# A change to a kernel

A Trainium2 kernel in Tile for eight cores. Each change is traced through the code before it is run; then its result is given, and at the end why.

## The inputs

From the reference program:

~~~python
kernel_name = 'mk_seq_preln_d2_jaxref_r8_324883'
~~~

The reference program's inputs, by name, type and shape, before any split over the cores:

~~~text
L0_attn_x: bfloat16 [2, 1024, 256]
L0_attn_W_attn: bfloat16 [256, 768]
L0_attn_W_proj: bfloat16 [256, 256]
L0_attn_lambda_q1: bfloat16 [256]
L0_attn_lambda_k1: bfloat16 [256]
L0_attn_lambda_q2: bfloat16 [256]
L0_attn_lambda_k2: bfloat16 [256]
L0_ffn_W_syn: bfloat16 [1024, 256]
L0_ffn_b_syn: bfloat16 [1024]
L0_ffn_W_out: bfloat16 [256, 1024]
L0_ffn_b_out: bfloat16 [256]
L0_ffn_gamma: bfloat16 [256]
L0_ffn_beta: bfloat16 [256]
L1_attn_Wq: bfloat16 [256, 2048]
L1_attn_Wk: bfloat16 [256, 2048]
L1_attn_Wv: bfloat16 [256, 2048]
L1_attn_Wo: bfloat16 [2048, 256]
L1_attn_bo: bfloat16 [256]
L1_ffn_w1: bfloat16 [256, 256]
L1_ffn_w3: bfloat16 [256, 256]
L1_ffn_w2: bfloat16 [256, 256]
L1_ffn_wr: bfloat16 [8, 256]
~~~

## The kernel

This version passes the check below.

~~~python
import ml_dtypes
import numpy as np
import concourse.bass as bass
import concourse.tile as tile
from concourse import mybir
BF = mybir.dt.bfloat16
F32 = mybir.dt.float32
ALU = mybir.AluOpType
ACT = mybir.ActivationFunctionType
AX = mybir.AxisListType
LAM_INIT = 0.2
EPS = 1e-5
AIM = 93.5
GAIN3 = 0.6
ZAIM = 1.33
DENS = 1024 * 0.1647
GROUP = [list(range(8))]
def input_shard_spec():
    return {"L0_attn_x": ("core_a", None, None)}
def _consts():
    ident = np.eye(128, dtype=np.float32)
    sel = np.zeros((2, 2, 2, 128, 128), np.float32)
    for p in range(2):
        for a in range(2):
            for g in range(2):
                for d in range(8):
                    qr = g * 64 + (2 * p + a) * 8 + d
                    kr = 32 + qr
                    e = 64 * a + g * 8 + d
                    sel[0, p, 0, qr, e] = 1
                    sel[0, p, 1, qr, e + 16] = 1
                    sel[0, p, 0, qr, e + 48] = 1
                    sel[1, p, 0, kr, e] = 1
                    sel[1, p, 0, kr, e + 16] = 1
                    sel[1, p, 1, kr, e + 48] = 1
    mats = [ident] + [sel[q, p, l] for q in range(2) for p in range(2) for l in range(2)]
    bfc = np.concatenate(mats, axis=1).astype(ml_dtypes.bfloat16)
    sc = 8 ** -0.5
    hs = np.zeros((64, 16, 128), np.float32)
    for e in range(128):
        for hp in range(16):
            hs[2 * hp + e // 64, hp, e] = 1
            hs[32 + 2 * hp + e // 64, hp, e] = 1
    hs = np.concatenate([hs[:, 0:8], hs[:, 8:16]], axis=0).reshape(128, 1024).astype(ml_dtypes.bfloat16)
    f = np.zeros((128, 3 + 128 + 17), np.float32)
    f[0:32, 0] = sc
    f[32:64, 0] = 1.0
    f[96:128, 0] = 1.0
    f[64:96, 1] = -sc
    for r in (32, 33, 96, 97):
        f[r, 2] = 1.0
    f[:, 3:131] = ident
    f[:, 131:148] = np.arange(17)
    bm = np.zeros((8, 128, 2), np.float32)
    for r in range(8):
        bm[r, :, r // 4] = 1.0 - LAM_INIT
    return bfc, f, bm, hs
def kernel(tc, ins, outs):
    nc = tc.nc
    out = outs[0]
    x = ins["L0_attn_x"]
    bfc_np, fc_np, bm_np, hs_np = _consts()
    hs_d = nc.inline_tensor(hs_np, name="hsel")
    bfc_d = nc.inline_tensor(bfc_np, name="bfc")
    fc_d = nc.inline_tensor(fc_np, name="fcc")
    bm_d = nc.inline_tensor(bm_np, name="bmask")
    PE, V, S, G = nc.tensor, nc.vector, nc.scalar, nc.gpsimd
    pid_v = nc.vector.partition_id()
    b4_v = nc.vector.snap((pid_v // 4) * 4)
    with tc.sbuf_pool(name="sb", bufs=1) as sb, tc.sbuf_pool(name="wk", bufs=2) as wk, \
            tc.psum_pool(name="ps", bufs=2) as ps:
        def ps_s(dt=F32, w=1024):
            return ps.tile([128, w], dt, name="s", tag="s", bufs=2)
        def ps_t(dt=F32, w=512):
            return ps.tile([128, w], dt, name="t", tag="t", bufs=3)
        def ps_o(dt=F32, w=512):
            return ps.tile([128, w], dt, name="o", tag="o", bufs=1)
        def ps_m(dt=F32, w=512):
            return ps.tile([128, w], dt, name="m", tag="t", bufs=3)
        ET = mybir.EngineType
        man = tc.manual_schedule(engines={ET.PE, ET.Activation, ET.DVE, ET.Pool, ET.SP})
        man.__enter__()
        S.preload_act_table_set("natural_log_exp_and_others")
        xb = sb.tile([128, 8, 256], BF, name="xb", tag="J4")
        idb = sb.tile([128, 128], BF, name="idb")
        for h in range(2):
            nc.sync.dma_start(out=xb[:, 4 * h:4 * h + 4, :],
                              in_=x[0, 512 * h:512 * h + 512, :].rearrange("(t p) e -> p t e", p=128))
            if h == 0:
                nc.sync.dma_start(out=idb[:], in_=bfc_d[:, 0:128])
        cb = sb.tile([128, bfc_np.shape[1]], BF, name="cb")
        fc = sb.tile([128, fc_np.shape[1]], F32, name="fc")
        lamv = sb.tile([128, 4, 2], BF, name="lamv")
        for i, n in enumerate(("q1", "k1", "q2", "k2")):
            G.dma_start(out=lamv[:, i, :], in_=ins["L0_attn_lambda_" + n].rearrange("(p c) -> p c", c=2))
        nc.sync.dma_start(out=fc[:], in_=fc_d[:])
        pid_a = nc.scalar.partition_id()
        j_a = nc.scalar.snap(pid_a % 4)
        wst = sb.tile([128, 2, 192], BF, name="wst")
        wa = ins["L0_attn_W_attn"].rearrange("(k p) n -> p k n", p=128)
        for k in range(2):
            nc.scalar.dma_start(out=wst[:, k, 0:128].rearrange("p (g c) -> p g c", g=4),
                                in_=wa[:, k, 0:512].rearrange("p (g c) -> p g c", g=4)[:, :, bass.ds(j_a * 32, 32)])
        nc.scalar.dma_start(out=wst[:, :, 128:192], in_=wa[:, :, bass.ds(j_a * 64 + 512, 64)])
        pid_s = nc.sync.partition_id()
        j_s = nc.sync.snap(pid_s % 4)
        nc.sync.dma_start(out=cb[:], in_=bfc_d[:])
        wsw = sb.tile([128, 4096], BF, name="wsw", tag="W8")
        wsyn = wsw[:, 0:2048].rearrange("p (t d) -> p t d", t=8)
        wout = wsw[:, 2048:4096].rearrange("p (t d) -> p t d", t=2)
        nc.sync.dma_start(out=wsyn, in_=ins["L0_ffn_W_syn"].rearrange("(t p) d -> p t d", p=128))
        nc.sync.dma_start(out=wout, in_=ins["L0_ffn_W_out"].rearrange("(t p) d -> p t d", p=128))
        bm = sb.tile([128, 2], F32, name="bm")
        nc.sync.dma_start(out=bm[:], in_=bm_d[bass.ds(pid_s, 1)].rearrange("o p c -> (o p) c"))
        xo = sb.tile([128, 2, 256], BF, name="xo")
        nc.sync.dma_start(out=xo[:], in_=x[0, bass.ds(j_s * 256, 256), :].rearrange("(t p) e -> p t e", p=128))
        wpj = sb.tile([128, 2, 256], BF, name="wpj")
        nc.sync.dma_start(out=wpj[:], in_=ins["L0_attn_W_proj"].rearrange("(k p) n -> p k n", p=128))
        bs8 = sb.tile([128, 8], BF, name="bs8")
        nc.sync.dma_start(out=bs8[:], in_=ins["L0_ffn_b_syn"].rearrange("(p c) -> p c", c=8))
        bsr = sb.tile([64, 1024], BF, name="bsr")
        G.memset(bsr[:], 0.0)
        for r in (0, 32):
            nc.sync.dma_start(out=bsr[r:r + 1, :], in_=ins["L0_ffn_b_syn"].rearrange("(o c) -> o c", o=1))
        w132 = sb.tile([128, 3, 2, 256], BF, name="w132")
        for i, n in enumerate(("w1", "w3", "w2")):
            nc.sync.dma_start(out=w132[:, i], in_=ins["L1_ffn_" + n].rearrange("(t p) d -> p t d", p=128))
        wr = sb.tile([8, 256], BF, name="wr")
        nc.sync.dma_start(out=wr[:], in_=ins["L1_ffn_wr"][:])
        vecs = sb.tile([128, 4, 256], BF, name="vecs")
        for i, n in enumerate(("L0_ffn_b_out", "L0_ffn_gamma", "L0_ffn_beta", "L1_attn_bo")):
            nc.sync.dma_start(out=vecs[:, i, :], in_=ins[n][:].partition_broadcast(128))
        wqkv = sb.tile([128, 3, 2, 2048], BF, name="wqkv")
        for i, n in enumerate(("Wk", "Wv", "Wq")):
            nc.sync.dma_start(out=wqkv[:, i], in_=ins["L1_attn_" + n].rearrange("(k p) n -> p k n", p=128))
        hsel = sb.tile([128, 1024], BF, name="hsel")
        nc.sync.dma_start(out=hsel[:], in_=hs_d[:])
        wo = sb.tile([128, 16, 256], BF, name="wo")
        nc.sync.dma_start(out=wo[:], in_=ins["L1_attn_Wo"].rearrange("(k p) n -> p k n", p=128))
        ident = idb[:]
        def sel(q, p, l):
            o = 128 * (1 + q * 4 + p * 2 + l)
            return cb[:, o:o + 128]
        identf = fc[:, 3:131]
        onesm = sb.tile([128, 128], BF, name="onesm")
        V.memset(onesm[:], 1.0 / 256)
        onesf = sb.tile([128, 128], F32, name="onesf")
        V.memset(onesf[:], 1.0)
        epst = sb.tile([128, 1], F32, name="epst")
        V.memset(epst[:], EPS)
        onesb5 = onesm[:].unsqueeze(1).to_broadcast([128, 4, 128])
        def busy(n):
            wp = ps_t()
            for i in range(n):
                PE.matmul(wp[:].rearrange("p (a b) -> p a b", a=4), onesm[:], onesb5, start=True, stop=True)
        busy(6)
        zt, qbz = [], []
        for i in range(2):
            z_ = sb.tile([128, 2, 2, 64], BF, name=f"ztile{i}")
            G.memset(z_[:], 0.0)
            zt.append(z_)
            b_ = sb.tile([128, 2, 128], BF, name=f"qbz{i}")
            qbz.append(b_)
        kvbd = [sb.tile([128, 8, 128], BF, name=f"kvbd{c}") for c in range(2)]
        ksb = sb.tile([128, 16, 2], BF, name="ksb")
        onesb = sb.tile([128, 1], BF, name="onesb")
        G.memset(onesb[:], 1.0)
        vaug = sb.tile([128, 8, 4, 17], BF, name="vaug")
        G.memset(vaug[:, :, :, 16:17], 1.0)
        xT = sb.tile([128, 2, 1024], BF, name="xT", tag="E4")
        st = sb.tile([128, 8, 6], F32, name="st")
        mv = sb.tile([128, 8, 2], F32, name="mv")
        r8 = sb.tile([128, 8], F32, name="r8")
        mps = ps_o()
        wc = sb.tile([128, 2, 192], F32, name="wc")
        whi = sb.tile([128, 2, 192], BF, name="whi")
        wlo = sb.tile([128, 2, 192], BF, name="wlo")
        tps = []
        for hf in range(2):
            tp = ps_t(BF, 1024)
            tps.append(tp)
            for t in range(4):
                for k in range(2):
                    PE.transpose(tp[:, (k * 4 + t) * 128:(k * 4 + t + 1) * 128],
                                 xb[:, 4 * hf + t, k * 128:(k + 1) * 128], ident)
        for k in range(2):
            PE.matmul(mps[:, 0:192], onesm[:], wst[:, k, :], start=k == 0, stop=k == 1)
        def stats(t):
            V.bn_stats(st[:, t, :], xb[:, t, :])
        def r_half(h):
            S.activation(r8[:, 4 * h:4 * h + 4], mv[:, 4 * h:4 * h + 4, 1], ACT.Ln, bias=epst[:])
            S.activation(r8[:, 4 * h:4 * h + 4], r8[:, 4 * h:4 * h + 4], ACT.Exp, scale=-0.5)
        def xT_half(h):
            S.copy(xT[:, :, h * 512:(h + 1) * 512], tps[h][:].rearrange("p (k q) -> p k q", k=2))
        lp = wk.tile([128, 2, 2], F32, name="lp")
        G.tensor_tensor(lp[:], lamv[:, 0:4:2, :], lamv[:, 1:4:2, :], ALU.mult)
        lr = wk.tile([128, 2], F32, name="lr")
        G.tensor_tensor(lr[:], lp[:, :, 0], lp[:, :, 1], ALU.add)
        lps = ps_t()
        PE.matmul(lps[:, 0:2], onesf[:], lr[:], start=True, stop=True)
        le = wk.tile([128, 2], F32, name="le")
        lam = wk.tile([128, 1], F32, name="lam")
        svec = sb.tile([128, 1], F32, name="svec")
        rbp = [ps_t() for h in range(2)]
        qk = [ps_s() for h in range(2)]
        def qk_mm(h):
            for n, (w, k) in enumerate(((whi, 0), (whi, 1), (wlo, 0), (wlo, 1))):
                PE.matmul(qk[h][:, 0:512], w[:, k, 0:128], xT[:, k, h * 512:(h + 1) * 512],
                          start=n == 0, stop=n == 3)
        def rb_mm(h):
            for t in range(4):
                PE.matmul(rbp[h][:, t * 128:(t + 1) * 128], r8[:, 4 * h + t:4 * h + t + 1].to_broadcast([128, 128]),
                          identf, start=True, stop=True)
        for t in range(4):
            stats(t)
        for t in range(4):
            V.bn_aggr(mv[:, t, :], st[:, t, :])
        xT_half(0)
        r_half(0)
        S.activation(le[:], lps[:, 0:2], ACT.Exp)
        G.tensor_tensor(lam[:], le[:, 0:1], le[:, 1:2], ALU.subtract)
        G.tensor_scalar(lam[:], lam[:], LAM_INIT, None, ALU.add)
        G.tensor_tensor(svec[:], fc[:, 1:2], lam[:], ALU.mult)
        G.tensor_tensor(svec[:], svec[:], fc[:, 0:1], ALU.add)
        for t in range(4, 7):
            stats(t)
        for k in range(2):
            V.tensor_tensor(wc[:, k, :], wst[:, k, :], mps[:, 0:192], ALU.subtract)
        V.tensor_copy(whi[:], wc[:])
        V.tensor_tensor(wlo[:], wc[:], whi[:], ALU.subtract)
        stats(7)
        for t in range(4, 8):
            V.bn_aggr(mv[:, t, :], st[:, t, :])
        rb_mm(0)
        qk_mm(0)
        rb = sb.tile([128, 1024], F32, name="rb", tag="B4")
        qkf = sb.tile([128, 1024], F32, name="qkf", tag="C4")
        qhi = sb.tile([128, 1024], BF, name="qhi", tag="Q2a")
        qlo = sb.tile([128, 1024], BF, name="qlo", tag="Q2b")
        def hs(h):
            return slice(h * 512, (h + 1) * 512)
        xT_half(1)
        S.activation(rb[:, hs(0)], rbp[0][:], ACT.Copy, scale=svec[:])
        V.tensor_tensor(qkf[:, hs(0)], qk[0][:, 0:512], rb[:, hs(0)], ALU.mult)
        r_half(1)
        S.copy(qhi[:, hs(0)], qkf[:, hs(0)])
        qk_mm(1)
        V.tensor_tensor(qlo[:, hs(0)], qkf[:, hs(0)], qhi[:, hs(0)], ALU.subtract)
        rb_mm(1)
        S.activation(rb[:, hs(1)], rbp[1][:], ACT.Copy, scale=svec[:])
        qa = [sb.tile([128, 1024], BF, name=f"qa{p}") for p in range(2)]
        ka = [sb.tile([128, 1024], BF, name=f"ka{p}") for p in range(2)]
        def expand(which, p, h, eng):
            dst = (qa, ka)[which][p]
            hs = slice(h * 512, (h + 1) * 512)
            e = ps_t()
            PE.matmul(e[:], sel(which, p, 0), qhi[:, hs], start=True, stop=False)
            PE.matmul(e[:], sel(which, p, 1), qlo[:, hs], start=False, stop=True)
            if eng is V:
                V.tensor_scalar(dst[:, hs], e[:], fc[:, 2:3] if which == 1 else 0.0, None, ALU.add)
            elif which == 1:
                S.activation(dst[:, hs], e[:], ACT.Identity, bias=fc[:, 2:3])
            else:
                S.copy(dst[:, hs], e[:])
        def v_proj():
            vps = ps_t()
            for t in range(8):
                for k in range(2):
                    PE.matmul(vps[:, t * 64:(t + 1) * 64], xT[:, k, t * 128:(t + 1) * 128], whi[:, k, 128:192],
                              start=k == 0, stop=k == 1)
            V.tensor_tensor(vaug[:, :, :, 0:16], vps[:].rearrange("p (t h d) -> p t h d", t=8, h=4),
                            r8[:].unsqueeze(2).unsqueeze(3).to_broadcast([128, 8, 4, 16]), ALU.mult)
        absum = sb.tile([128, 2], F32, name="absum")
        junk = sb.tile([128, 2048], BF, name="junk", tag="J4")
        sca = sb.tile([128, 2], F32, name="sca")
        thr = sb.tile([128, 2], F32, name="thr")
        nthr = sb.tile([128, 2], F32, name="nthr")
        tern = sb.tile([128, 4096], BF, name="tern", tag="T8")
        tsyn = tern[:, 0:2048]
        tout = tern[:, 2048:4096]
        ta = sb.tile([128, 2048], BF, name="ta", tag="D4")
        tb = sb.tile([128, 2048], BF, name="tb", tag="C4")
        def scales_a():
            S.activation(junk[:], wsw[:, 0:2048], ACT.Abs, accum_out=absum[:, 0:1])
            S.activation(junk[:], wsw[:, 2048:4096], ACT.Abs, accum_out=absum[:, 1:2])
        def scales_b():
            aps = ps_o()
            PE.matmul(aps[:, 0:2], onesf[:], absum[:], start=True, stop=True)
            asb = wk.tile([128, 2], F32, name="asb")
            S.copy(asb[:], aps[:, 0:2])
            G.tensor_scalar(sca[:], asb[:], 1.0 / (1024 * 256), None, ALU.mult)
            G.tensor_scalar(thr[:], sca[:], 1e-8, 0.5, ALU.add, ALU.mult)
            G.tensor_scalar(nthr[:], thr[:], -1.0, None, ALU.mult)
            G.tensor_scalar(rs1[:], sca[:, 0:1], 1e-30, None, ALU.max)
        def ternary(c, lo, hi, eng):
            sl = slice(c * 2048 + lo, c * 2048 + hi)
            eng.tensor_scalar(ta[:, lo:hi], wsw[:, sl], thr[:, c:c + 1], None, ALU.is_gt)
            eng.tensor_scalar(tb[:, lo:hi], wsw[:, sl], nthr[:, c:c + 1], None, ALU.is_lt)
            eng.tensor_tensor(tern[:, sl], ta[:, lo:hi], tb[:, lo:hi], ALU.subtract)
        tsT = sb.tile([128, 2, 1024], BF, name="tsT", tag="E4")
        toT = sb.tile([128, 8, 256], BF, name="toT")
        def tern_T(c, q, tp):
            for i in range(4 * q, 4 * q + 4):
                if c == 0:
                    k, t = i // 8, i % 8
                    src = tsyn[:, t * 256 + k * 128:t * 256 + (k + 1) * 128]
                else:
                    n, t = i // 2, i % 2
                    src = tout[:, t * 1024 + n * 128:t * 1024 + (n + 1) * 128]
                o = (i * 128) % tp.shape[1]
                PE.transpose(tp[:, o:o + 128], src, ident)
        fst = sb.tile([128, 3], F32, name="fst")
        jk8 = sb.tile([128, 8], F32, name="jk8")
        bsc = sb.tile([64, 1024], F32, name="bsc", tag="B4")
        bhl = sb.tile([64, 1024], BF, name="bhl")
        ones1 = sb.tile([64, 128], BF, name="ones1")
        rs1 = sb.tile([128, 1], F32, name="rs1")
        t0 = sb.tile([128, 1], F32, name="t0")
        sig = sb.tile([128, 1], F32, name="sig0")
        base0 = sb.tile([128, 1], F32, name="base0")
        astep = sb.tile([128, 2], F32, name="astep")
        dstep3 = sb.tile([128, 1], F32, name="dstep3")
        dstep = sb.tile([128, 1], F32, name="dstep")
        def stats_a():
            V.reciprocal(rs1[:], rs1[:])
            G.memset(ones1[:], 1.0)
            V.tensor_scalar(jk8[:], bs8[:], rs1[:], 0.0, ALU.mult, ALU.add, accum_out=fst[:, 1:2])
            V.scalar_tensor_tensor(jk8[:], jk8[:], 1.0, jk8[:], ALU.mult, ALU.mult, accum_out=fst[:, 2:3])
        def bias_ops():
            hv = (slice(0, 512), slice(512, 1024))
            for h in hv:
                yield lambda: G.tensor_scalar(bsc[:, h], bsr[:, h], rs1[0:64, :], None, ALU.mult)
            yield lambda: G.tensor_copy(bhl[:], bsc[:])
            for h in hv:
                yield lambda: G.tensor_tensor(bhl[32:33, h], bsc[32:33, h], bhl[32:33, h], ALU.subtract)
        def stats_b(sp):
            f3 = sb.tile([128, 3], F32, name="f3")
            V.tensor_scalar(f3[:], sp[:, 0:3], 1.0 / 1024, None, ALU.mult)
            nv = sb.tile([128, 1], F32, name="nv")
            V.scalar_tensor_tensor(nv[:], f3[:, 1:2], f3[:, 1:2], f3[:, 2:3], ALU.mult, ALU.subtract)
            V.tensor_tensor(nv[:], f3[:, 0:1], nv[:], ALU.subtract)
            V.tensor_scalar(nv[:], nv[:], 1e-20, None, ALU.max)
            S.activation(sig[:], nv[:], ACT.Ln)
            S.activation(sig[:], sig[:], ACT.Exp, scale=0.5)
            return f3
        def stats_c(f3):
            V.scalar_tensor_tensor(t0[:], sig[:], ZAIM, f3[:, 1:2], ALU.mult, ALU.add)
            V.scalar_tensor_tensor(base0[:], sig[:], ZAIM - AIM / DENS, f3[:, 1:2], ALU.mult, ALU.add)
            V.tensor_scalar(dstep[:], sig[:], 1.0 / DENS, None, ALU.mult)
            V.tensor_scalar(dstep3[:], sig[:], GAIN3 / DENS, None, ALU.mult)
            V.tensor_scalar(astep[:, 0:1], sig[:], AIM / DENS, None, ALU.mult)
            V.tensor_scalar(astep[:, 1:2], sig[:], GAIN3 * AIM / DENS, None, ALU.mult)
        send = sb.tile([128, 8, 128], BF, name="send")
        recv = sb.tile([128, 8, 128], BF, name="recv")
        mxs, ops, pts = {}, {}, {}
        def s_tile(n):
            u, p, h = n // 4, (n // 2) % 2, n % 2
            if u == 0:
                p, h = h, p
            if n % 4 == 0:
                mxs[u] = wk.tile([128, 2, 2, 2], F32, name="mx", tag="mx", bufs=3)
            tl = ps_s()
            for a in range(2):
                PE.matmul(tl[:, a * 512:(a + 1) * 512], qa[p][64 * a:64 * a + 64, u * 128:(u + 1) * 128],
                          ka[p][64 * a:64 * a + 64, h * 512:(h + 1) * 512], start=True, stop=True)
            V.tensor_reduce(mxs[u][:, p, :, h], tl[:].rearrange("p (a k) -> p a k", a=2), AX.X, ALU.max, negate=True)
        def z_ops(u, pp_=slice(0, 2)):
            z_ = zt[u % 2]
            mx = mxs[u]
            mm = wk.tile([128, 2, 2], F32, name="mm", tag="mm")
            V.tensor_tensor(mm[:, pp_], mx[:, pp_, :, 0], mx[:, pp_, :, 1], ALU.min)
            G.tensor_copy(z_[:, pp_, :, 32], mm[:, pp_])
            G.tensor_tensor(z_[:, pp_, :, 33], mm[:, pp_], z_[:, pp_, :, 32], ALU.subtract)
        def z_mm(u, ps_=(0, 1)):
            z_ = zt[u % 2]
            us = slice(u * 128, (u + 1) * 128)
            m = ps_m()
            for p in ps_:
                ms = slice(p * 128, (p + 1) * 128)
                PE.matmul(m[:, ms], sel(0, p, 0), qhi[:, us], start=True, stop=False)
                PE.matmul(m[:, ms], sel(0, p, 1), qlo[:, us], start=False, stop=False)
                PE.matmul(m[:, ms], z_[:, p].rearrange("p a c -> p (a c)"), ident, start=False, stop=True)
            n = len(ps_)
            S.copy(qbz[u % 2][:, ps_[0]:ps_[0] + n, :],
                   m[:, ps_[0] * 128:(ps_[0] + n) * 128].rearrange("p (b q) -> p b q", b=n))
        def st_pair(i):
            u, p, c = i // 8, (i // 4) % 2, (i // 2) % 2
            wide = i >= 52
            if wide:
                w = ps_s()
                tl = [w[:, 0:512], w[:, 512:1024]]
            else:
                tl = [ps_t()[:], ps_t()[:]]
            for kk in range(4):
                kt = 4 * c + kk
                for a in range(2):
                    r_ = slice(64 * a, 64 * a + 64)
                    PE.matmul(tl[a][:, kk * 128:(kk + 1) * 128], ka[p][r_, kt * 128:(kt + 1) * 128],
                              qbz[u % 2][r_, p, :], start=True, stop=True)
            if wide:
                pt = wk.tile([128, 1024], BF, name="ptw", tag="ptw", bufs=2)
                S.activation(pt[:], w[:], ACT.Exp)
                for a in range(2):
                    pts[i + a] = pt[:, a * 512:(a + 1) * 512]
            else:
                for a in range(2):
                    pt = wk.tile([128, 512], BF, name="pt", tag="pt", bufs=4)
                    S.activation(pt[:], tl[a], ACT.Exp)
                    pts[i + a] = pt[:]
        def pv(i):
            u, p, c, a = i // 8, (i // 4) % 2, (i // 2) % 2, i % 2
            h = 2 * p + a
            if i % 8 == 0:
                ops[u] = ps_o()
            for kk in range(4):
                PE.matmul(ops[u][:, h * 17:(h + 1) * 17], pts[i][:, kk * 128:(kk + 1) * 128],
                          vaug[:, 4 * c + kk, h, :], start=(i % 8 == 0 and kk == 0),
                          stop=(i % 8 == 7 and kk == 3), skip_group_check=True)
        osbs = {}
        def finish_a(u):
            osbs[u] = wk.tile([128, 4, 17], F32, name="osb", tag="osb")
            S.copy(osbs[u][:].rearrange("p h d -> p (h d)"), ops[u][:, 0:68])
        def finish_b(u):
            osb = osbs[u]
            E_ = V if u == 7 else G
            rcm = wk.tile([128, 2, 4], F32, name="rcm")
            rc = wk.tile([128, 4], F32, name="rc")
            V.reciprocal(rc[:], osb[:, :, 16])
            E_.tensor_tensor(rcm[:], bm[:].unsqueeze(2).to_broadcast([128, 2, 4]),
                            rc[:].unsqueeze(1).to_broadcast([128, 2, 4]), ALU.mult)
            s, c = u // 2, (u % 2) * 64
            for b in range(2):
                E_.tensor_tensor(send[:, 4 * b + s, c:c + 64].rearrange("p (h d) -> p h d", h=4), osb[:, :, 0:16],
                                rcm[:, b, :].unsqueeze(2).to_broadcast([128, 4, 16]), ALU.mult)
        fin = []
        expand(0, 0, 0, S)
        expand(1, 0, 0, V)
        V.tensor_tensor(qkf[:, hs(1)], qk[1][:, 0:512], rb[:, hs(1)], ALU.mult)
        expand(0, 1, 0, S)
        expand(1, 1, 0, S)
        S.copy(qhi[:, hs(1)], qkf[:, hs(1)])
        bops = bias_ops()
        zp = None
        for n in range(32 + 7):
            if n < 32:
                s_tile(n)
                if n == 29:
                    z_ops(7, slice(0, 1))
                elif n == 31:
                    z_ops(7, slice(1, 2))
                elif n % 4 == 3:
                    z_ops(n // 4)
            if n == 0:
                V.tensor_tensor(qlo[:, hs(1)], qkf[:, hs(1)], qhi[:, hs(1)], ALU.subtract)
            if n == 1:
                expand(1, 0, 1, S)
                expand(1, 1, 1, S)
            if n == 2:
                scales_a()
            if n == 3:
                v_proj()
            if n == 4:
                expand(0, 0, 1, S)
                expand(0, 1, 1, S)
            for u in fin:
                finish_b(u)
            fin = []
            if n == 32:
                z_mm(7, (0,))
            if n == 33:
                z_mm(7, (1,))
            if 31 <= n < 35:
                busy(2)
            g = n - 6
            if 0 <= g < 32:
                st_pair(2 * g)
            if 1 <= g < 33:
                for i in (2 * g - 2, 2 * g - 1):
                    pv(i)
                    if i % 8 == 7:
                        finish_a(i // 8)
                        fin.append(i // 8)
            if n % 4 == 1 and 5 <= n < 33:
                z_mm((n - 5) // 4)
            if n == 5:
                scales_b()
            if n == 7:
                stats_a()
            if n in (8, 9, 12, 13, 16):
                next(bops)()
            if n in (17, 20, 24):
                k = (17, 20, 24).index(n)
                ternary(0, k * 256, k * 256 + 256, G)
            if n == 28:
                G.memset(ksb[:], 0.0)
            if n == 32:
                ternary(0, 768, 2048, V)
                ternary(1, 0, 2048, V)
                tsp = []
            if 34 <= n < 38:
                if n % 2 == 0:
                    tsp.append(ps_t(BF, 1024))
                tern_T(0, n - 34, tsp[-1])
                if n % 2 == 1:
                    k = len(tsp) - 1
                    V.tensor_copy(tsT[:, k, :], tsp[k][:])
        for u in fin:
            finish_b(u)
        zp = [ps_s()]
        S.activation(junk[:], tsyn, ACT.Abs, accum_out=fst[:, 0:1])
        zp.append(ps_s())
        def bias_mm(t):
            for h in range(2):
                PE.matmul(zp[t][:, h * 512:(h + 1) * 512], ones1[:], bhl[:, h * 512:(h + 1) * 512],
                          start=True, stop=False, skip_group_check=True)
        bias_mm(0)
        toTf = toT[:].rearrange("p a b -> p (a b)")
        for h in range(2):
            tp = ps_t(BF, 1024)
            for q in range(2):
                tern_T(1, 2 * h + q, tp)
            V.tensor_copy(toTf[:, h * 1024:(h + 1) * 1024], tp[:])
        bias_mm(1)
        with tc.collective(replica_groups=GROUP, shared_outs=[recv[:]], sems=1) as cc:
            (rs,) = cc.sems
            inc = cc.remote_dma_broadcast_einops(recv[:], send[:], remote_sem=rs, rearrange="R P S F -> S P R F")
            cc.wait_inc(rs, inc, acquire=[recv[:]])
        G.memset(kvbd[0][:], 0.0)
        G.memset(kvbd[1][:], 0.0)
        def rstd(r, var):
            S.activation(r, var, ACT.Ln, bias=epst[:])
            S.activation(r, r, ACT.Exp, scale=-0.5)
        def transp(dst, src, eng=None):
            tp = ps_t(BF, 1024)
            for k in range(2):
                for t in range(2):
                    PE.transpose(tp[:, (k * 2 + t) * 128:(k * 2 + t + 1) * 128], src[:, t, k * 128:(k + 1) * 128],
                                 ident)
            (eng or V.tensor_copy)(dst[:].rearrange("p a b -> p (a b)"), tp[:, 0:512])
        attT = sb.tile([128, 2, 256], BF, name="attT")
        x1 = sb.tile([128, 2, 256], F32, name="x1")
        xf = sb.tile([128, 2, 256], F32, name="xf")
        xfb = sb.tile([128, 2, 256], BF, name="xfb")
        xfT = sb.tile([128, 2, 256], BF, name="xfT")
        s6 = sb.tile([128, 2, 6], F32, name="s6")
        m2 = sb.tile([128, 2, 2], F32, name="m2")
        r2 = sb.tile([128, 2], F32, name="r2")
        att = sb.tile([128, 2, 256], BF, name="att")
        for t in range(2):
            V.tensor_tensor(att[:, t, :].rearrange("p (j c) -> p j c", j=4), recv[:, 0:4, t * 64:(t + 1) * 64],
                            recv[:, 4:8, t * 64:(t + 1) * 64], ALU.add)
            tp = ps_t(BF, 1024)
            for k in range(2):
                PE.transpose(tp[:, k * 128:(k + 1) * 128], att[:, t, k * 128:(k + 1) * 128], ident)
            (V.tensor_copy if t == 1 else S.copy)(attT[:, :, t * 128:(t + 1) * 128],
                                                  tp[:, 0:256].rearrange("p (k q) -> p k q", k=2))
        pps = []
        for t in range(2):
            pp = ps_t()
            pps.append(pp)
            for k in range(2):
                PE.matmul(pp[:, 0:256], attT[:, k, t * 128:(t + 1) * 128], wpj[:, k, :], start=k == 0, stop=k == 1)
        busy(5)
        def x1_a(t):
            V.bn_stats(s6[:, t, :], x1[:, t, :])
            V.bn_aggr(m2[:, t, :], s6[:, t, :])
            rstd(r2[:, t:t + 1], m2[:, t, 1:2])
        def x1_b(t):
            V.tensor_scalar(xfb[:, t, :], x1[:, t, :], m2[:, t, 0:1], r2[:, t:t + 1], ALU.subtract, ALU.mult)
            tp = ps_t(BF, 1024)
            for k in range(2):
                PE.transpose(tp[:, k * 128:(k + 1) * 128], xfb[:, t, k * 128:(k + 1) * 128], ident)
            (V.tensor_copy if t == 1 else S.copy)(xfT[:, :, t * 128:(t + 1) * 128],
                                                  tp[:, 0:256].rearrange("p (k q) -> p k q", k=2))
        for t in range(2):
            V.tensor_tensor(x1[:, t, :], pps[t][:, 0:256], xo[:, t, :], ALU.add)
            if t == 0:
                x1_a(0)
        def z_mm2(t):
            for h in range(2):
                for k in range(2):
                    PE.matmul(zp[t][:, h * 512:(h + 1) * 512], xfT[:, k, t * 128:(t + 1) * 128],
                              tsT[:, k, h * 512:(h + 1) * 512], start=False, stop=k == 1, skip_group_check=True)
        x1_b(0)
        x1_a(1)
        z_mm2(0)
        x1_b(1)
        z_mm2(1)
        sp = ps_o()
        PE.matmul(sp[:, 0:3], onesf[:], fst[:], start=True, stop=True)
        f3 = stats_b(sp)
        for t in range(2):
            G.tensor_scalar(xf[:, t, :], x1[:, t, :], m2[:, t, 0:1], r2[:, t:t + 1], ALU.subtract, ALU.mult)
        G.tensor_tensor(xf[:], xf[:], vecs[:, 0, :].unsqueeze(1).to_broadcast([128, 2, 256]), ALU.add)
        stats_c(f3)
        zs = sb.tile([128, 2, 1024], F32, name="zs", tag="Q8")
        jv = sb.tile([128, 1024], BF, name="jv", tag="Q2a")
        js = sb.tile([128, 1024], BF, name="js", tag="Q2b")
        zm = sb.tile([128, 2, 1024], F32, name="zm", tag="A8")
        cand = sb.tile([128, 2, 72], F32, name="cand")
        m17 = sb.tile([128, 2, 17], F32, name="m17")
        cn = sb.tile([128, 2, 4], F32, name="cn")
        tt = sb.tile([128, 2, 3], F32, name="tt")
        ntt = sb.tile([128, 2, 3], F32, name="ntt")
        dd = sb.tile([128, 2, 3], F32, name="dd")
        thz = sb.tile([128, 2], F32, name="thz")
        zb = sb.tile([128, 2, 1024], BF, name="zb", tag="D4")
        S.copy(zb[:, 0, :], zp[0][:])
        S.copy(zb[:, 1, :], zp[1][:])
        for t in range(2):
            S.copy(zs[:, t, :], zp[t][:])
        def count(t, n, thr_):
            V.tensor_scalar(jv[:], zb[:, t, :], thr_, None, ALU.is_ge, ALU.add, accum_out=cn[:, t, n:n + 1])
        def step(t, n):
            base = base0[:] if n == 0 else dd[:, t, n - 1:n]
            V.tensor_scalar(tt[:, t, n:n + 1], cn[:, t, n:n + 1], dstep3[:] if n == 2 else dstep[:], base,
                            ALU.mult, ALU.add)
            if n < 2:
                V.tensor_scalar(dd[:, t, n:n + 1], tt[:, t, n:n + 1], astep[:, n:n + 1], None, ALU.subtract)
        hid = sb.tile([128, 2, 1024], BF, name="hid", tag="B4")
        hT = sb.tile([128, 8, 256], BF, name="hT", tag="C4")
        def segmax(t, g):
            V.max(cand[:, t, g * 8:(g + 1) * 8], zm[:, t, g * 128:(g + 1) * 128])
        def mask(t):
            if t == 1:
                G.tensor_tensor(zm[:, t, :], js[:], zs[:, t, :], ALU.mult)
                return
            V.scalar_tensor_tensor(zm[:, t, :], zs[:, t, :], tt[:, t, 2:3], zs[:, t, :], ALU.is_lt, ALU.mult)
        def exact(t):
            S.activation(js[:], zp[t][:], ACT.Sign, bias=tt[:, t, 2:3], scale=-1.0, accum_out=cn[:, t, 3:4])
        def pick_ops(t):
            yield lambda: V.max(m17[:, t, 1:9], cand[:, t, 0:64])
            yield lambda: V.tensor_scalar(dd[:, t, 2:3], cn[:, t, 3:4], 0.5, 102.0 - 512.0, ALU.mult, ALU.add)
            yield lambda: V.match_replace(zm[:, t, 0:64], m17[:, t, 1:9], cand[:, t, 0:64], 0.0)
            yield lambda: V.max(m17[:, t, 9:17], zm[:, t, 0:64])
            yield lambda: V.scalar_tensor_tensor(cand[:, t, 0:17], fc[:, 131:148], dd[:, t, 2:3], m17[:, t, :],
                                                 ALU.is_equal, ALU.mult, accum_out=thz[:, t:t + 1])
            yield lambda: V.tensor_scalar(thz[:, t:t + 1], thz[:, t:t + 1], 0.0, None, ALU.max)
        yps = {}
        def hid_T(t):
            yps[t] = ps_o() if t == 0 else ps_m()
            for h in range(2):
                tp = ps_s(BF, 2048)
                for n in range(4):
                    c = (4 * h + n) * 128
                    PE.transpose(tp[:, n * 128:(n + 1) * 128], hid[:, t, c:c + 128], ident)
                S.copy(hT[:, 4 * h:4 * h + 4, t * 128:(t + 1) * 128],
                       tp[:, 0:512].rearrange("p (n q) -> p n q", n=4))
            for n in range(8):
                PE.matmul(yps[t][:, 0:256], hT[:, n, t * 128:(t + 1) * 128], toT[:, n, :], start=n == 0, stop=n == 7)
        def make_hid(t):
            V.scalar_tensor_tensor(hid[:, t, :], zs[:, t, :], thz[:, t:t + 1], zs[:, t, :], ALU.is_ge, ALU.mult)
        x2 = sb.tile([128, 2, 256], F32, name="x2")
        hb = sb.tile([128, 2, 256], BF, name="hb")
        sc2 = sb.tile([128, 1], F32, name="sc2")
        G.tensor_tensor(sc2[:], sca[:, 0:1], sca[:, 1:2], ALU.mult)
        G.tensor_tensor(x1[:], x1[:], vecs[:, 2, :].unsqueeze(1).to_broadcast([128, 2, 256]), ALU.add)
        ys = [wk.tile([128, 256], F32, name="y", tag="y") for t in range(2)]
        def ln_stats(t, src):
            V.bn_stats(s6[:, t, :], src)
            V.bn_aggr(m2[:, t, :], s6[:, t, :])
            rstd(r2[:, t:t + 1], m2[:, t, 1:2])
        def y_a(t):
            V.scalar_tensor_tensor(ys[t][:], yps[t][:, 0:256], sc2[:], xf[:, t, :], ALU.mult, ALU.add)
            ln_stats(t, ys[t][:])
            V.scalar_tensor_tensor(ys[t][:], ys[t][:], m2[:, t, 0:1], vecs[:, 1, :], ALU.subtract, ALU.mult)
        def y_b(t):
            V.scalar_tensor_tensor(x2[:, t, :], ys[t][:], r2[:, t:t + 1], x1[:, t, :], ALU.mult, ALU.add)
            ln_stats(t, x2[:, t, :])
        def y_c(t):
            V.tensor_scalar(hb[:, t, :], x2[:, t, :], m2[:, t, 0:1], r2[:, t:t + 1], ALU.subtract, ALU.mult)
        def cnt(t, n):
            count(t, n, t0[:] if n == 0 else tt[:, t, n - 1:n])
        w132T = sb.tile([128, 3, 2, 256], BF, name="w132T")
        wrT = sb.tile([128, 2, 8], BF, name="wrT")
        def w_T(i):
            tp = ps_t(BF, 1024)
            for k in range(2):
                for t in range(2):
                    PE.transpose(tp[:, (k * 2 + t) * 128:(k * 2 + t + 1) * 128],
                                 w132[:, i, t, k * 128:(k + 1) * 128], ident)
            if i == 0:
                for k in range(2):
                    PE.transpose(tp[:, 512 + k * 8:512 + (k + 1) * 8], wr[:, k * 128:(k + 1) * 128], ident[0:8, 0:8])
                S.copy(wrT[:].rearrange("p a b -> p (a b)"), tp[:, 512:528])
            S.activation(w132T[:, i].rearrange("p a b -> p (a b)"), tp[:, 0:512], ACT.Copy,
                         scale=1.0 if i == 0 else 0.5)
        cnt(0, 0)
        step(0, 0)
        cnt(0, 1)
        cnt(1, 0)
        step(0, 1)
        step(1, 0)
        cnt(0, 2)
        cnt(1, 1)
        step(0, 2)
        exact(0)
        step(1, 1)
        mask(0)
        cnt(1, 2)
        segmax(0, 0)
        step(1, 2)
        exact(1)
        for i in range(3):
            w_T(i)
        mask(1)
        for g in range(1, 8):
            segmax(0, g)
        for t in range(2):
            V.tensor_copy(m17[:, t, 0:1], tt[:, t, 2:3])
        for op in pick_ops(0):
            op()
        make_hid(0)
        hid_T(0)
        for g in range(8):
            segmax(1, g)
        for op in pick_ops(1):
            op()
        make_hid(1)
        y_a(0)
        hid_T(1)
        y_b(0)
        y_c(0)
        busy(14)
        y_a(1)
        y_b(1)
        y_c(1)
        hbT = sb.tile([128, 2, 256], BF, name="hbT")
        transp(hbT, hb)
        man.__exit__(None, None, None)
        man = tc.manual_schedule(engines={ET.PE, ET.Activation, ET.DVE})
        man.__enter__()
        kn = sb.tile([128, 2, 2048], BF, name="kn", tag="T8")
        vn = sb.tile([128, 2, 2048], BF, name="vn", tag="W8")
        qT = sb.tile([128, 16, 256], BF, name="qT", tag="Q8")
        def evac(dst, src, eng, relu):
            if eng is V:
                (V.tensor_scalar(dst, src, 0.0, None, ALU.max) if relu else V.tensor_copy(dst, src))
            else:
                S.activation(dst, src, ACT.Relu if relu else ACT.Copy)
        def unit(mode, fill, dst, relu):
            if mode == "t":
                for h in range(2):
                    tl = ps_t()
                    fill(h, tl[:])
                    evac(dst[:, h * 512:(h + 1) * 512], tl[:], V if h == 0 else S, relu)
            else:
                tl = ps_s()
                for h in range(2):
                    fill(h, tl[:, h * 512:(h + 1) * 512])
                evac(dst, tl[:], V if mode == "V" else S, relu)
        def proj(i, t, c, mode):
            def fill(h, o):
                cs = c * 1024 + h * 512
                for k in range(2):
                    PE.matmul(o, hbT[:, k, t * 128:(t + 1) * 128], wqkv[:, i, k, cs:cs + 512],
                              start=k == 0, stop=k == 1)
            unit(mode, fill, (kn, vn)[i][:, t, c * 1024:(c + 1) * 1024], i == 0)
        def qproj(g, mode):
            def fill(h, o):
                for i in range(2):
                    f = g * 4 + 2 * h + i
                    for k in range(2):
                        PE.matmul(o[:, i * 256:(i + 1) * 256], wqkv[:, 2, k, f * 128:(f + 1) * 128], hbT[:, k, :],
                                  start=k == 0, stop=k == 1)
            unit(mode, fill, qT[:, g * 4:(g + 1) * 4, :].rearrange("p a b -> p (a b)"), True)
        kvs = [sb.tile([128, 512 + 32 * (1 - c)], BF, name=f"kvs{c}") for c in range(2)]
        kva = [sb.tile([128, 8, 512 + 32 * (1 - c)], BF, name=f"kva{c}", tag=f"ex{c}") for c in range(2)]
        ksall = kva[0][:, :, 512:544]
        def gather(dst, src):
            with tc.collective(replica_groups=GROUP, shared_outs=[dst], sems=1) as cc:
                (rs,) = cc.sems
                inc = cc.remote_dma_broadcast_einops(dst, src, remote_sem=rs, repeat="R p f -> S p R f")
                cc.wait_inc(rs, inc, acquire=[dst])
        def kv_half(c):
            for b in range(2):
                pp = ps_t()
                for i in range(4):
                    hp = c * 8 + 4 * b + i
                    for t in range(2):
                        PE.matmul(pp[:, i * 128:(i + 1) * 128], vn[:, t, hp * 128:(hp + 1) * 128],
                                  kn[:, t, hp * 128:(hp + 1) * 128], start=t == 0, stop=t == 1)
                pv_ = pp[:].rearrange("p (a b e) -> p a b e", a=4, b=2)
                kv_ = kvs[c][:, 256 * b:256 * b + 256].rearrange("p (a e) -> p a e", a=4)
                for r in range(2):
                    r_ = slice(64 * r, 64 * r + 64)
                    (V.tensor_copy if b == 0 else S.copy)(kv_[r_], pv_[r_, :, r, :])
        proj(0, 0, 0, "V")
        proj(0, 1, 0, "S")
        proj(1, 0, 0, "t")
        proj(1, 1, 0, "V")
        proj(0, 0, 1, "S")
        proj(0, 1, 1, "t")
        kv_half(0)
        ksp = ps_o()
        for hp in range(16):
            for t in range(2):
                PE.matmul(ksp[:, hp:hp + 1], kn[:, t, hp * 128:(hp + 1) * 128], onesb[:, 0:1],
                          start=t == 0, stop=t == 1)
        V.tensor_copy(kvs[0][:, 512:528], ksp[:, 0:16])
        V.tensor_tensor(kvs[0][:, 528:544], ksp[:, 0:16], kvs[0][:, 512:528], ALU.subtract)
        gather(kva[0][:], kvs[0][:])
        proj(1, 0, 1, "V")
        proj(1, 1, 1, "t")
        qproj(0, "S")
        kv_half(1)
        gather(kva[1][:], kvs[1][:])
        def kvsum(c):
            k01 = sb.tile([128, 2, 512], BF, name=f"k01{c}")
            yield lambda: V.tensor_tensor(k01[:], kva[c][:, bass.ds(b4_v, 2), 0:512],
                                          kva[c][:, bass.ds(b4_v + 2, 2), 0:512], ALU.add)
            k01v = k01[:].rearrange("p r (a e) -> p r a e", a=8)
            for hf in range(2):
                prt = slice(64 * hf, 64 * hf + 64)
                yield lambda: V.tensor_tensor(kvbd[c][prt, :, 64 * hf:64 * hf + 64], k01v[prt, 0], k01v[prt, 1],
                                              ALU.add)
        w2 = sb.tile([128, 16, 256], BF, name="w2", tag="T8")
        def w2_unit(g, mode):
            def fill(h, o):
                for i in range(2):
                    hp = g * 4 + 2 * h + i
                    PE.matmul(o[:, i * 256:(i + 1) * 256], kvbd[hp // 8][:, hp % 8, :], wo[:, hp, :], start=True, stop=True)
            unit(mode, fill, w2[:, g * 4:(g + 1) * 4, :].rearrange("p a b -> p (a b)"), False)
        for op in kvsum(0):
            op()
        qproj(1, "S")
        qproj(2, "t")
        ksum = sb.tile([128, 16], F32, name="ksum")
        V.tensor_reduce(ksum[:], ksall[:, bass.ds(b4_v, 4), :].rearrange("p r (l a) -> p a r l", l=2), AX.XY, ALU.add)
        for hf in range(2):
            V.tensor_copy(ksb[64 * hf:64 * hf + 64, :, hf], ksum[64 * hf:64 * hf + 64, :])
        qproj(3, "t")
        w2_unit(0, "S")
        dn = ps_o()
        for hp in range(16):
            for t in range(2):
                PE.matmul(dn[:, t * 32 + 2 * hp:t * 32 + 2 * hp + 2], qT[:, hp, t * 128:(t + 1) * 128], ksb[:, hp, :],
                          start=True, stop=True)
        w2_unit(1, "S")
        rd = sb.tile([128, 2, 32], F32, name="rd")
        rdb = sb.tile([128, 2, 4, 32], BF, name="rdb")
        V.tensor_scalar(rd[:].rearrange("p t h -> p (t h)"), dn[:, 0:64], 1e-6, None, ALU.max)
        V.reciprocal(rd[:], rd[:])
        rd2 = rd[:].unsqueeze(2).to_broadcast([128, 2, 2, 32])
        V.tensor_copy(rdb[:, :, 0::2, :], rd2)
        V.tensor_tensor(rdb[:, :, 1::2, :], rd2, rdb[:, :, 0::2, :], ALU.subtract)
        busy(4)
        rtp = ps_t(BF, 1024)
        for t in range(2):
            PE.transpose(rtp[:, t * 128:(t + 1) * 128], rdb[:, t].rearrange("p a h -> p (a h)"), ident)
        rdT = sb.tile([128, 256], BF, name="rdT")
        S.copy(rdT[:], rtp[:, 0:256])
        for op in kvsum(1):
            op()
        qn = sb.tile([128, 16, 256], BF, name="qn", tag="W8")
        bcs = sb.tile([128, 4, 512], BF, name="bcs", tag="A8")
        wops = [ps_o(), None]
        def norm(t, g):
            tl = [ps_t(), ps_s(w=512)]
            ts_ = slice(t * 128, (t + 1) * 128)
            for i in range(4):
                for a in range(2):
                    r_ = slice(64 * a, 64 * a + 64)
                    j = g * 4 + i
                    PE.matmul(tl[a][:, i * 128:(i + 1) * 128], hsel[r_, j * 128:(j + 1) * 128],
                              rdT[r_, ts_], start=True, stop=True)
            v_ = [tl[a][:].rearrange("p (i q) -> p i q", i=4) for a in range(2)]
            b_ = bcs[:, 2 * t + g, :].rearrange("p (i q) -> p i q", i=4)
            S.copy(b_, v_[1])
            V.tensor_tensor(qn[:, g * 4:g * 4 + 4, ts_], v_[0], qT[:, g * 4:g * 4 + 4, ts_], ALU.mult)
            V.tensor_tensor(qn[:, 8 + g * 4:12 + g * 4, ts_], b_, qT[:, 8 + g * 4:12 + g * 4, ts_], ALU.mult)
        norm(0, 0)
        w2_unit(2, "S")
        busy(2)
        norm(0, 1)
        w2_unit(3, "S")
        wops[1] = ps_m()
        def y_mm(t, g):
            for n in list(range(g * 4, g * 4 + 4)) + list(range(8 + g * 4, 12 + g * 4)):
                PE.matmul(wops[t][:, 0:256], qn[:, n, t * 128:(t + 1) * 128], w2[:, n, :],
                          start=n == 0, stop=n == 15)
        norm(1, 0)
        y_mm(0, 0)
        norm(1, 1)
        tnh = sb.tile([128, 1], F32, name="tnh")
        S.activation(tnh[:], epst[:], ACT.Tanh)
        y_mm(0, 1)
        y_mm(1, 0)
        y_mm(1, 1)
        x3 = sb.tile([128, 2, 256], F32, name="x3")
        x3b = sb.tile([128, 2, 256], BF, name="x3b")
        h3 = sb.tile([128, 2, 256], BF, name="h3")
        h3T = sb.tile([128, 2, 256], BF, name="h3T")
        h1T = sb.tile([128, 2, 256], BF, name="h1T")
        h2 = sb.tile([128, 2, 256], BF, name="h2")
        gt = sb.tile([128, 2, 8], BF, name="gt")
        G.tensor_tensor(x2[:], x2[:], vecs[:, 3, :].unsqueeze(1).to_broadcast([128, 2, 256]), ALU.add)
        ve = sb.tile([128, 2], F32, name="ve")
        mhalf = sb.tile([128, 1], F32, name="mhalf")
        G.memset(mhalf[:], -0.5)
        def x3_a(t):
            V.tensor_tensor(x3[:, t, :], wops[t][:, 0:256], x2[:, t, :], ALU.add)
            V.bn_stats(s6[:, t, :], x3[:, t, :])
            V.bn_aggr(m2[:, t, :], s6[:, t, :])
            V.tensor_scalar(ve[:, t:t + 1], m2[:, t, 1:2], EPS, None, ALU.add)
            G.tensor_tensor(r2[:, t:t + 1], ve[:, t:t + 1], mhalf[:], ALU.pow)
        def x3_b(t):
            V.tensor_scalar(h3[:, t, :], x3[:, t, :], m2[:, t, 0:1], r2[:, t:t + 1], ALU.subtract, ALU.mult)
            tp = ps_t(BF, 1024)
            for k in range(2):
                PE.transpose(tp[:, k * 128:(k + 1) * 128], h3[:, t, k * 128:(k + 1) * 128], ident)
            S.copy(h3T[:, :, t * 128:(t + 1) * 128], tp[:, 0:256].rearrange("p (k q) -> p k q", k=2))
        def silu_a(src):
            e = wk.tile([128, 256], F32, name="sig", tag="sig")
            S.activation(e[:], src, ACT.Tanh, scale=0.5)
            return e
        def silu_b(dst, e, src):
            if len(dst.shape) == 3:
                V.scalar_tensor_tensor(dst, e[:].rearrange("p (a b) -> p a b", a=2), 1.0,
                                       src.rearrange("p (a b) -> p a b", a=2), ALU.add, ALU.mult)
            else:
                V.scalar_tensor_tensor(dst, e[:], 1.0, src, ALU.add, ALU.mult)
        def ffn_a(t):
            ts_ = slice(t * 128, (t + 1) * 128)
            pp = ps_s()
            for i in range(2):
                for k in range(2):
                    PE.matmul(pp[:, i * 128:(i + 1) * 128], w132T[:, 0, k, i * 128:(i + 1) * 128], h3T[:, k, ts_],
                              start=k == 0, stop=k == 1)
            for k in range(2):
                PE.matmul(pp[:, 512:520], h3T[:, k, ts_], wrT[:, k, :], start=k == 0, stop=k == 1)
            return pp, silu_a(pp[:, 0:256])
        def ffn_a2(t, pe):
            silu_b(h1T[:, :, t * 128:(t + 1) * 128], pe[1], pe[0][:, 0:256])
        ges = {}
        def route_a(t, pp):
            lg = pp[:, 512:520]
            m8 = wk.tile([128, 8], F32, name="m8")
            V.max(m8[:], lg)
            nm = wk.tile([128, 1], F32, name="nm")
            V.tensor_scalar(nm[:], m8[:, 0:1], -1.0, None, ALU.mult)
            ges[t] = wk.tile([128, 8], F32, name="ge"), m8
            S.activation(ges[t][0][:], lg, ACT.Exp, bias=nm[:])
        def route_b(t, pp):
            ge, m8 = ges[t]
            gs = wk.tile([128, 1], F32, name="gs")
            V.scalar_tensor_tensor(ge[:], pp[:, 512:520], m8[:, 1:2], ge[:], ALU.is_ge, ALU.mult, accum_out=gs[:])
            V.reciprocal(gs[:], gs[:])
            V.tensor_scalar(gt[:, t, :], ge[:], gs[:], None, ALU.mult)
        def ffn_b(t):
            pp = ps_t()
            for k in range(2):
                PE.matmul(pp[:, 0:256], h1T[:, k, t * 128:(t + 1) * 128], w132T[:, 1, k, :], start=k == 0, stop=k == 1)
            silu_b(h2[:, t, :], silu_a(pp[:, 0:256]), pp[:, 0:256])
        x3_a(0)
        x3_b(0)
        x3_a(1)
        f0 = ffn_a(0)
        x3_b(1)
        for t in range(2):
            G.tensor_copy(x3b[:, t, :], x3[:, t, :])
        xall = sb.tile([128, 8, 512], BF, name="xall", tag="ex0")
        gather(xall[:], x3b[:].rearrange("p a b -> p (a b)"))
        ffn_a2(0, f0)
        route_a(0, f0[0])
        f1 = ffn_a(1)
        ffn_a2(1, f1)
        route_a(1, f1[0])
        route_b(0, f0[0])
        ffn_b(0)
        route_b(1, f1[0])
        ffn_b(1)
        yp = ps_o()
        for i in range(2):
            for t in range(2):
                PE.matmul(yp[:, i * 8:(i + 1) * 8], h2[:, t, i * 128:(i + 1) * 128], gt[:, t, :],
                          start=t == 0, stop=t == 1)
        ysb = sb.tile([128, 16], F32, name="ysb")
        V.tensor_copy(ysb[:], yp[:, 0:16])
        of = out.rearrange("a b c -> (a b) c")
        nc.sync.dma_start(out=of[8:128, :], in_=xall[8:128, 0, 0:256])
        nc.sync.dma_start(out=of[128:256, :], in_=xall[:, 0, 256:512])
        for r in range(1, 8):
            nc.sync.dma_start(out=of[r * 256:(r + 1) * 256, :].rearrange("(t p) e -> p t e", p=128),
                              in_=xall[:, r, :].rearrange("p (t e) -> p t e", t=2))
        yall = sb.tile([128, 8, 16], F32, name="yall")
        gather(yall[:], ysb[:])
        ytb = sb.tile([128, 16], BF, name="ytb")
        with nc.allow_low_precision("rounded once, after the sum"):
            V.tensor_reduce(ytb[:], yall[:].rearrange("p r f -> p f r"), AX.X, ALU.add)
        fp = ps_t()
        for k in range(2):
            PE.matmul(fp[0:8, 0:256], ytb[:, k * 8:(k + 1) * 8], w132T[:, 2, k, :], start=k == 0, stop=k == 1)
        fo = sb.tile([8, 256], BF, name="fo")
        V.tensor_tensor(fo[:], fp[0:8, 0:256], x3[0:8, 0, :], ALU.add)
        nc.sync.dma_start(out=of[0:8, :], in_=fo[:])
        man.__exit__(None, None, None)
~~~

## The check

Each version is built for the chip and then run in the instruction-level simulator with its race detector on. The run must end, and the outputs must be finite and agree with the reference within bounds. A version can fail by a data race, a semaphore race, a deadlock, NaN or inf, wrong values, a read of memory that it has not written, or a refusal by the build. The simulator fills memory that was never written with NaN and refuses most reads of bytes that still belong to an earlier tile. Tile gives a tile its slot at its first write; tiles of one tag take their slots in the order in which the code first writes them, while other ready work may be reordered; a deadlock over slots is found when the kernel is built.

## Change 1, to the kernel above

~~~diff
--- before.py
+++ after.py
@@ -374,12 +374,14 @@
         def z_mm(u, ps_=(0, 1)):
             z_ = zt[u % 2]
             us = slice(u * 128, (u + 1) * 128)
-            m = ps_m()
+            m = (ops[u - 1] if u else ps_o())[:, 256:512]
             for p in ps_:
                 ms = slice(p * 128, (p + 1) * 128)
-                PE.matmul(m[:, ms], sel(0, p, 0), qhi[:, us], start=True, stop=False)
-                PE.matmul(m[:, ms], sel(0, p, 1), qlo[:, us], start=False, stop=False)
-                PE.matmul(m[:, ms], z_[:, p].rearrange("p a c -> p (a c)"), ident, start=False, stop=True)
+                PE.matmul(m[:, ms], sel(0, p, 0), qhi[:, us], start=u == 0 and p == 0, stop=False,
+                          skip_group_check=True)
+                PE.matmul(m[:, ms], sel(0, p, 1), qlo[:, us], start=False, stop=False, skip_group_check=True)
+                PE.matmul(m[:, ms], z_[:, p].rearrange("p a c -> p (a c)"), ident, start=False, stop=True,
+                          skip_group_check=True)
             n = len(ps_)
             S.copy(qbz[u % 2][:, ps_[0]:ps_[0] + n, :],
                    m[:, ps_[0] * 128:(ps_[0] + n) * 128].rearrange("p (b q) -> p b q", b=n))
@@ -581,18 +583,18 @@
                 for k in range(2):
                     PE.matmul(zp[t][:, h * 512:(h + 1) * 512], xfT[:, k, t * 128:(t + 1) * 128],
                               tsT[:, k, h * 512:(h + 1) * 512], start=False, stop=k == 1, skip_group_check=True)
+        sp = ps_o()
+        PE.matmul(sp[:, 0:3], onesf[:], fst[:], start=True, stop=True)
         x1_b(0)
         x1_a(1)
         z_mm2(0)
+        f3 = stats_b(sp)
         x1_b(1)
+        stats_c(f3)
         z_mm2(1)
-        sp = ps_o()
-        PE.matmul(sp[:, 0:3], onesf[:], fst[:], start=True, stop=True)
-        f3 = stats_b(sp)
         for t in range(2):
             G.tensor_scalar(xf[:, t, :], x1[:, t, :], m2[:, t, 0:1], r2[:, t:t + 1], ALU.subtract, ALU.mult)
         G.tensor_tensor(xf[:], xf[:], vecs[:, 0, :].unsqueeze(1).to_broadcast([128, 2, 256]), ALU.add)
-        stats_c(f3)
         zs = sb.tile([128, 2, 1024], F32, name="zs", tag="Q8")
         jv = sb.tile([128, 1024], BF, name="jv", tag="Q2a")
         js = sb.tile([128, 1024], BF, name="js", tag="Q2b")
~~~

### Trace

1. Hunks in order.
   - `z_mm`: target moves from a tag "t" tile to columns 256:512 of `ops[u - 1]` (tag "o", bufs=1, one 2 KiB bank), or of a fresh `ps_o()` for u=0. `start` is now true only for u=0, p=0, and `skip_group_check=True` is added.
   - Tail: `sp = ps_o()` and its matmul move before `x1_b(0)`, `stats_b(sp)` goes before `x1_b(1)`, and `stats_c(f3)` before `z_mm2(1)`. The old copies are removed.

2. Is `ops[u - 1]` present and alive at each call? `ops[u]` is made in `pv` at i=8u. Since i=2g-2 and g=n-6, that is n=4u+7. `finish_a(u)` follows i=8u+7, at n=4u+10. `z_mm(u)` runs at n=4u+5.
   - u=1: n=9; `ops[0]` is made at n=7 and finished at n=10.
   - u=4: n=21; `ops[3]` spans 19 to 22.
   - u=6: n=29; `ops[5]` spans 27 to 30.
   - u=7: n=32 and n=33; `ops[6]` spans 31 to 34.
   Every call lies inside the span, before the next tile of tag "o" is first written.

3. u=0: n=5 takes its own "o" tile. The previous holder, `mps`, was last read by the `wc` subtraction. Within n=5, `z_mm` precedes `scales_b()`, whose `aps` therefore takes the slot after the `qbz` copy. `ops[0]` follows at n=7, after the `asb` copy. Could PE and ScalarE wait in a ring? PE waits for the `qbz` copy, which waits only on earlier PE matmuls; the `asb` copy comes next on ScalarE. All edges point backwards in issue order, so no ring forms.

4. Written bits. The Trainium skill's PSUM page says a `first_mm` write clears the bits of the whole bank over the quadrants it writes, and a write without it overwrites where the bit is clear. For u≥1 the clearing write is `start=(i % 8 == 0 and kk == 0)`, over 128 partitions, so bits at 256:512 become clear. `z_mm` then writes p=0 at 256:384 and p=1 at 384:512: the first `sel` matmul overwrites, the next two add. Each half is written by just one such trio per tile, u=7 included, where the two calls use different halves. For u=0, p=0 starts with `first_mm` and p=1 meets clear bits.

5. Does `z_mm` damage the open `pv` sums? Those sit at columns 0:68, and for u≥1 no `z_mm` matmul has `start=True`, so their bits survive. `stop=True` does nothing to the bits. Later `pv` matmuls at new h still find columns 17h clear, as bits are per column. `finish_a` reads 0:68 only.

6. Bank conflict: ScalarE's `S.copy(qbz...)` reads the bank into which PE keeps putting `pv` results at n+1, in the same quadrants. Disjoint columns would not save this on the chip. However, copy and matmuls access one tile, and the framework tracks dependencies per bank within a tensor, so the next `pv` waits for the copy and the copy waits for the matmuls. Cost is a PE stall. `finish_a` is on ScalarE as well. The `st_pair` row-tiled matmuls go to "t" and "s" banks, not here.

7. Does a later `pv` then depend on something behind it? The copy follows `st_pair`'s Exp on ScalarE; those Exps need scores already issued by PE. No cycle. `qbz[u % 2]` keeps its write point: u=7 overwrites at n=32 and 33, while u=5 reads ended at g=23, n=29.

8. Shapes: `m` is [128, 256]; `m[:, ms]` is 128 wide; the copy takes 256 columns, or 128 from offset 0 or 128 for u=7. Four bytes per element, element-aligned, one bank.

9. Tail. `sp` needs "o" after `ops[7]`, finished at n=38. `fst[:, 0:1]` comes from the Abs activation and `fst[:, 1:3]` from `stats_a`, all earlier. `f3` is assigned before `stats_c(f3)`; `sig` is written in `stats_b` by ScalarE before `stats_c` reads it. `stats_c` results are first needed by `cnt(0, 0)`. The `xf` operations need only `x1`, `m2`, `r2`, still unmodified. The next "o" user is `yps[0]`, after `sp` was read.

10. Tail queues: ScalarE gets Ln and Exp of `sig` after `x1_a(1)`'s pair, and they depend on VectorE's `nv`, issued before `x1_b(1)`. VectorE's `x1_b(1)` depends on the earlier `r2`. Nothing waits forward.

11. No fault found. The riskiest access is the ScalarE read of a bank with an open `pv` group; tracked bank dependencies order it, and `start=(i % 8 == 0 and kk == 0)` supplies the clear bits. How the group check treats this mid-group read is not printed, though `skip_group_check=True` stands on every matmul involved. The forecast is a pass.

Verdict before the run: it passes the check (chance of passing: 85 in 100).

### Result

The version passed the check.

## Why change 1 passed

A near version produced NaN or inf:

~~~text
concourse.bass_interp.WorkerFailure: Worker process crashed during simulation: 1 (exit code 1), 2 (exit code 1), 3 (exit code 1), 4 (exit code 1), 5 (exit code 1), 6 (exit code 1), 7 (exit code 1), 8 (exit code 1)
Worker 1 raised bass_rust.NonfiniteError: rc_568 has 262 nonfinite elements, 25.5859375%
(The other workers' errors are in this exception's `raised`, and on stderr.)
~~~

From that version to this one:

~~~diff
--- before.py
+++ after.py
@@ -378,5 +378,6 @@
             for p in ps_:
                 ms = slice(p * 128, (p + 1) * 128)
-                PE.matmul(m[:, ms], sel(0, p, 0), qhi[:, us], start=True, stop=False, skip_group_check=True)
+                PE.matmul(m[:, ms], sel(0, p, 0), qhi[:, us], start=u == 0 and p == 0, stop=False,
+                          skip_group_check=True)
                 PE.matmul(m[:, ms], sel(0, p, 1), qlo[:, us], start=False, stop=False, skip_group_check=True)
                 PE.matmul(m[:, ms], z_[:, p].rearrange("p a c -> p (a c)"), ident, start=False, stop=True,
~~~

The easiest break is the shared bank. For u≥1 `z_mm(u)` writes columns 256:512 of `ops[u - 1]` while its `pv` sums in columns 0:68 are still open. The Trainium skill's PSUM page gives the deciding rule: a `first_mm` write clears the written bits, not the data, of the whole bank over the quadrants it writes, and a later write without it overwrites there. The line that keeps this right is `start=u == 0 and p == 0`. The clear then comes only from the u=0 tile's own first write or from `pv`'s `start=(i % 8 == 0 and kk == 0)`. Each 128-column half overwrites once, then adds.

The near version had `start=True`. In trip n=9, `z_mm(1)` runs after `pv(4)` and `pv(5)` and before `pv(6)` and `pv(7)`. The bits of heads 2 and 3 are cleared, so their c=1 matmuls replace the c=0 sums. Column 16, the softmax denominator, loses 512 keys. Where those held nearly all the weight, the rest can underflow to zero, and `V.reciprocal(rc[:], osb[:, :, 16])` gives inf. This is likely what `rc_568` reports; the message names neither unit nor head. Its 262 at 25.5859375% implies 1024 elements, while `rc` is [128, 4], 512. The read `rc[:].unsqueeze(1).to_broadcast([128, 2, 4])` has 1024 and takes each entry twice, so 131 entries of `rc` would fit, though the message does not name the instruction.

The trace in hindsight. The forecast was right. Steps 4 and 5 decided it: no `first_mm` from `z_mm` for u≥1, and the clear bits supplied by `pv`.

Step 6's "keeps putting `pv` results at n+1" is incomplete for u=7: `z_mm(7, (0,))` precedes `pv(50)` and `pv(51)` in the same trip, n=32. Step 7's "The copy follows `st_pair`'s Exp" fails there: both u=7 calls precede their trip's `st_pair`. Step 9's "need only `x1`, `m2`, `r2`" is false: the last `xf` operation also reads `vecs[:, 0, :]`. None changes the outcome.

The result settles step 11's doubt over the group check for this build. The bank ordering in step 6 rests on the framework's tracking; a chip run is not run.

To carry over. When a matmul target moves into a PSUM bank where another group is still accumulating, check every `start=` flag for what it clears across the whole bank, and find which earlier write leaves the new columns' bits clear.
